# A change to a kernel

A Trainium2 kernel in Tile for eight cores. Each change is traced through the code before it is run; then its result is given, and at the end why.

## The inputs

From the reference program:

~~~python
kernel_name = 'mk_prb_d1_jaxref_r4_0041d0'
~~~

The reference program's inputs, by name, type and shape, before any split over the cores:

~~~text
L0_attn_x: bfloat16 [4, 2048, 256]
L0_attn_w_q: bfloat16 [256, 256]
L0_attn_w_k: bfloat16 [256, 256]
L0_attn_w_v: bfloat16 [256, 256]
L0_attn_w_o: bfloat16 [256, 256]
L0_ffn_weight: bfloat16 [256, 256]
L0_ffn_bias: bfloat16 [256]
L0_ffn_delta_w: bfloat16 [256, 8]
L0_ffn_delta_act: bfloat16 [1]
~~~

## The kernel

This version passes the check below.

~~~python
import math
import concourse.bass as bass
import concourse.tile as tile
from concourse import mybir
F32 = mybir.dt.float32
BF16 = mybir.dt.bfloat16
I16 = mybir.dt.int16
I32 = mybir.dt.int32
ALU = mybir.AluOpType
ACTF = mybir.ActivationFunctionType
AX = mybir.AxisListType
N_CORES = 8
HEADS, HD, D = 16, 16, 256
OWN = 1024
NKT = 16
NPAIR = 8
LN2 = math.log(2.0)
QSCALE = 0.25 * 128.0 / LN2
EXP_SCALE = LN2 / 128.0
MARGIN = 70.0
SHIFTS = (0, 43, 85)
Y_BIAS = 16045.7606
D_KTS = (1, 4, 7, 10, 13)
GROUPS5 = (((0, 2), 1), ((3, 5), 4), ((6, 8), 7), ((9, 11), 10), ((12, 14, 15), 13))
def input_shard_spec():
    return {"L0_attn_x": (("core_a", "core_b"), None, None)}
def kernel(tc, ins, outs):
    nc = tc.nc
    out = outs[0]
    xf = ins["L0_attn_x"][:, :, :].flatten_outer_dims()
    pid = nc.sync.partition_id()
    cst = tc.alloc_tile_pool(name="cst", bufs=1)
    wrk = tc.alloc_tile_pool(name="wrk", bufs=3)
    pp = tc.alloc_tile_pool(name="pp", bufs=11)
    pd = tc.alloc_tile_pool(name="pd", bufs=4)
    ps_a = tc.alloc_tile_pool(name="ps_a", bufs=2, space=bass.MemoryType.PSUM)
    ps_d = tc.alloc_tile_pool(name="ps_d", bufs=3, space=bass.MemoryType.PSUM)
    ps_o = tc.alloc_tile_pool(name="ps_o", bufs=1, space=bass.MemoryType.PSUM)
    pools = [ps_o, ps_d, ps_a, pd, pp, wrk, cst]
    nc.scalar.preload_act_table_set("natural_log_exp_and_others")
    def misc_ps(shape, dtype=F32):
        return ps_d.tile(shape, dtype, tag="d", name="misc")
    def big_ps(shape):
        return ps_a.tile(shape, F32, tag="a", name="big")
    x_sb = cst.tile([128, 16, D], BF16, name="x_sb")
    own0 = nc.sync.snap((pid % 2) * OWN)
    oth0 = nc.sync.snap(OWN - (pid % 2) * OWN)
    for g in range(4):
        base = own0 if g < 2 else oth0
        rows = xf[bass.ds(base + (g % 2) * 512, 512), :]
        nc.sync.dma_start(
            out=x_sb[:, g * 4 : g * 4 + 4, :],
            in_=rows.rearrange("(t p) d -> p t d", p=128),
        )
    wraw = {}
    for nm in ("w_k", "w_q", "w_v", "w_o"):
        t = cst.tile([128, 2, D], BF16, name=nm)
        nc.scalar.dma_start(out=t[:], in_=ins["L0_attn_" + nm][:, :].rearrange("(c p) i -> p c i", p=128))
        wraw[nm] = t
    wf_raw = cst.tile([128, 2, D], BF16, name="wf_raw")
    nc.gpsimd.dma_start(out=wf_raw[:], in_=ins["L0_ffn_weight"][:, :].rearrange("(c p) i -> p c i", p=128))
    dw = cst.tile([128, 2, 8], BF16, name="dw")
    nc.gpsimd.dma_start(out=dw[:], in_=ins["L0_ffn_delta_w"][:, :].rearrange("(c p) i -> p c i", p=128))
    bias_sb = cst.tile([1, D], BF16, name="bias_sb")
    nc.gpsimd.dma_start(out=bias_sb[:], in_=ins["L0_ffn_bias"][:].rearrange("(a i) -> a i", a=1))
    da = cst.tile([128, 1], BF16, name="da")
    nc.gpsimd.dma_start(out=da[:], in_=ins["L0_ffn_delta_act"][:].rearrange("(a i) -> a i", a=1).to_broadcast([128, 1]))
    ones_f = cst.tile([128, 128], F32, name="ones_f")
    nc.gpsimd.memset(ones_f[:], 1.0)
    id_f = cst.tile([128, 128], F32, name="id_f")
    nc.gpsimd.affine_select(out=id_f[:], in_=ones_f[:], compare_op=ALU.is_equal, fill=0.0, base=0,
                            pattern=[[-1, 128]], channel_multiplier=1)
    ident = cst.tile([128, 128], BF16, name="ident")
    nc.vector.tensor_copy(ident[:], id_f[:])
    eps_t = cst.tile([128, 1], F32, name="eps_t")
    nc.gpsimd.memset(eps_t[:], 1e-5)
    tiny_t = cst.tile([128, 1], F32, name="tiny_t")
    nc.gpsimd.memset(tiny_t[:], 1e-18)
    ones512 = cst.tile([128, 512], BF16, name="ones512")
    nc.gpsimd.memset(ones512[:], 1.0)
    e_k = cst.tile([128, 64], BF16, name="e_k")
    nc.gpsimd.memset(e_k[:], 0.0)
    nc.gpsimd.memset(e_k[0:1, 16:17], 1.0)
    nc.gpsimd.memset(e_k[0:1, 48:49], 1.0)
    sel = cst.tile([128, 2, 17], BF16, name="sel")
    for j in range(2):
        nc.vector.tensor_add(sel[:, j, :], ident[:, 32 * j : 32 * j + 17], ident[:, 64 + 32 * j : 64 + 32 * j + 17])
    v_sb = cst.tile([128, NKT, HEADS, 32], BF16, name="v_sb")
    nc.gpsimd.memset(v_sb[:], 1.0)
    wqt = cst.tile([128, 2, HEADS, 32], BF16, name="wqt")
    wkt = cst.tile([128, 2, HEADS, 32], BF16, name="wkt")
    nc.gpsimd.memset(wqt[:], 0.0)
    nc.gpsimd.memset(wkt[:], 0.0)
    cpl = cst.tile([128, 8, HEADS, 32], BF16, name="cpl")
    nc.gpsimd.memset(cpl[:], 0.0)
    mv = cst.tile([128, 16, 2], F32, name="mv")
    rstd = cst.tile([128, 16], F32, name="rstd")
    nbias = cst.tile([128, 16], F32, name="nbias")
    xt = cst.tile([128, 2, 2048], BF16, name="xt")
    def layernorm(g):
        for t in range(4 * g, 4 * g + 4):
            st = wrk.tile([128, 6], F32, tag="bn", name="st")
            nc.vector.bn_stats(st[:], x_sb[:, t, :])
            nc.vector.bn_aggr(mv[:, t, :], st[:])
        sl = slice(4 * g, 4 * g + 4)
        lnv = wrk.tile([128, 4], F32, tag="lnv", name="lnv")
        nc.scalar.activation(lnv[:], mv[:, sl, 1], ACTF.Ln, bias=eps_t[:])
        nc.scalar.activation(rstd[:, sl], lnv[:], ACTF.Exp, scale=-0.5)
        nc.vector.scalar_tensor_tensor(nbias[:, sl], mv[:, sl, 0], -1.0, rstd[:, sl], op0=ALU.mult, op1=ALU.mult)
        xn_bf = wrk.tile([128, 4, D], BF16, tag="xn", name="xn_bf", bufs=2)
        for t in range(4 * g, 4 * g + 4):
            nc.vector.tensor_scalar(xn_bf[:, t - 4 * g, :], x_sb[:, t, :], rstd[:, t : t + 1], nbias[:, t : t + 1],
                                    op0=ALU.mult, op1=ALU.add)
        for fc in range(2):
            tp = misc_ps([128, 512], BF16)
            for i in range(4):
                nc.tensor.transpose(tp[:, i * 128 : (i + 1) * 128],
                                    xn_bf[:, i, fc * 128 : (fc + 1) * 128], ident[:])
            nc.scalar.copy(xt[:, fc, g * 512 : (g + 1) * 512], tp[:])
    def transpose_w(src):
        tp = misc_ps([128, 2, D], BF16)
        for fc in range(2):
            for c in range(2):
                nc.tensor.transpose(tp[:, fc, c * 128 : (c + 1) * 128], src[:, c, fc * 128 : (fc + 1) * 128], ident[:])
        return tp
    def pad_heads(dst, tp):
        for fc in range(2):
            nc.vector.tensor_copy(dst[:, fc, :, 0:16], tp[:, fc, :].rearrange("p (h d) -> p h d", h=HEADS))
    pad_heads(wkt, transpose_w(wraw["w_k"]))
    pad_heads(wqt, transpose_w(wraw["w_q"]))
    def simple_t(nm):
        t = cst.tile([128, 2, D], BF16, name=nm + "t")
        nc.vector.tensor_copy(t[:], transpose_w(wraw[nm])[:])
        return t
    wqf = simple_t("w_q")
    wkf = simple_t("w_k")
    wvt = simple_t("w_v")
    for g in range(4):
        layernorm(g)
    k2 = cst.tile([128, HEADS, 16], F32, name="k2")
    q2 = cst.tile([128, 8, HEADS], F32, name="q2")
    def norms2(wt, t, dst):
        ps = misc_ps([128, D])
        for fc in range(2):
            nc.tensor.matmul(ps[:], lhsT=xt[:, fc, t * 128 : (t + 1) * 128], rhs=wt[:, fc, :], start=fc == 0, stop=fc == 1)
        sq = wrk.tile([128, D], F32, tag="sq", name="sq")
        nc.scalar.activation(sq[:], ps[:], ACTF.Square)
        nc.vector.tensor_reduce(dst, sq[:].rearrange("p (h d) -> p h d", h=HEADS), axis=AX.X, op=ALU.add)
    def shifts():
        kmx = cst.tile([128, HEADS], F32, name="kmx")
        nc.vector.tensor_reduce(kmx[:], k2[:], axis=AX.X, op=ALU.max)
        tp = misc_ps([16, 128])
        nc.tensor.transpose(tp[:], kmx[:], id_f[:])
        km1 = cst.tile([16, 1], F32, name="km1")
        nc.vector.tensor_reduce(km1[:], tp[:], axis=AX.X, op=ALU.max)
        kd = cst.tile([16, 16], F32, name="kd")
        nc.vector.tensor_scalar_mul(kd[:], id_f[0:16, 0:16], km1[:])
        kb = misc_ps([128, 16])
        nc.tensor.matmul(kb[:], lhsT=ones_f[0:16, :], rhs=kd[:], start=True, stop=True)
        lnk = cst.tile([128, HEADS], F32, name="lnk")
        nc.scalar.activation(lnk[:], kb[:], ACTF.Ln, bias=tiny_t[:])
        lnq = cst.tile([128, 8, HEADS], F32, name="lnq")
        nc.scalar.activation(lnq[:], q2[:], ACTF.Ln, bias=tiny_t[:])
        nc.vector.tensor_add(lnq[:], lnq[:], lnk[:].unsqueeze(1).to_broadcast([128, 8, HEADS]))
        nc.scalar.activation(lnq[:], lnq[:], ACTF.Exp, scale=0.5)
        nc.vector.tensor_scalar(cpl[:, :, :, 16], lnq[:], -1.0, 4.0 * MARGIN, op0=ALU.mult, op1=ALU.add)
    for t in range(16):
        norms2(wkf, t, k2[:, :, t])
        if t < 8:
            norms2(wqf, t, q2[:, t, :])
    qts, kts = [], []
    for p in range(NPAIR):
        qts.append(cst.tile([128, OWN], BF16, name=f"qt{p}"))
        kts.append(cst.tile([128, OWN], BF16, name=f"kt{p}"))
    xt_kt = xt[:].rearrange("p f (a b t) -> p f a b t", b=2, t=128)
    def proj_k(p):
        ps = big_ps([128, 2, 512])
        for m in range(2):
            for fc in range(2):
                for c in range(2):
                    nc.tensor.matmul(ps[64 * c : 64 * c + 64, m, :],
                                     lhsT=wkt[:, fc, 2 * p : 2 * p + 2, :].rearrange("p h d -> p (h d)"),
                                     rhs=xt_kt[:, fc, 4 * m : 4 * m + 4, c, :], start=fc == 0, stop=False)
            for c in range(2):
                nc.tensor.matmul(ps[64 * c : 64 * c + 64, m, :], lhsT=e_k[:], rhs=ones512[:], start=False, stop=True)
        nc.scalar.copy(kts[p][:], ps[:].rearrange("p a b -> p (a b)"))
    def proj_q(p, qb, eng):
        ps = misc_ps([128, 512])
        for fc in range(2):
            for c in range(2):
                o = ps[64 * c : 64 * c + 64, :]
                nc.tensor.matmul(o, lhsT=wqt[:, fc, 2 * p : 2 * p + 2, :].rearrange("p h d -> p (h d)"),
                                 rhs=xt[:, fc, qb * 512 : (qb + 1) * 512], start=fc == 0, stop=fc == 1)
            if fc == 1:
                continue
            for t in range(4):
                for c in range(2):
                    o = ps[64 * c : 64 * c + 64, :]
                    nc.tensor.matmul(o[:, t * 128 : (t + 1) * 128],
                                     lhsT=cpl[:, qb * 4 + t, 2 * p : 2 * p + 2, :].rearrange("p h d -> p (h d)"),
                                     rhs=ident[:], start=False, stop=False)
        dst = qts[p][:, qb * 512 : (qb + 1) * 512]
        if eng == "act":
            nc.scalar.mul(dst, ps[:], QSCALE)
        else:
            nc.vector.tensor_scalar_mul(dst, ps[:], QSCALE)
    def proj_v(k4):
        ps = big_ps([128, 4, D])
        for i in range(4):
            kt = 4 * k4 + i
            for fc in range(2):
                nc.tensor.matmul(ps[:, i, :], lhsT=xt[:, fc, kt * 128 : (kt + 1) * 128], rhs=wvt[:, fc, :],
                                 start=fc == 0, stop=fc == 1)
        src = ps[:].rearrange("p k (h d) -> p (k h) d", h=HEADS)
        dst = v_sb[:, 4 * k4 : 4 * k4 + 4, :, 0:16].rearrange("p k h d -> p (k h) d")
        nc.scalar.copy(dst, src)
    v_x = cst.tile([128, len(D_KTS), 2, HEADS, 32], BF16, name="v_x")
    def scaled_v(i):
        for z in range(2):
            nc.gpsimd.tensor_scalar(v_x[:, i, z, :, :], v_sb[:, D_KTS[i], :, :], 2.0 ** (-SHIFTS[z + 1] / 128.0), 0.0,
                                    op0=ALU.mult, op1=ALU.add)
    for k in range(4):
        proj_v(k)
    for i in range(len(D_KTS)):
        scaled_v(i)
    for p in range(NPAIR):
        proj_k(p)
    shifts()
    proj_q(0, 0, "dve")
    wot = simple_t("w_o")
    def fp4_quant(xs, dst_q, n):
        mg = wrk.tile([128, n], I32, tag="mg", name="mg", bufs=1)
        nc.vector.tensor_single_scalar(mg[:], xs.bitcast(I32), 0x7F800000, op=ALU.bitwise_and)
        mgf = wrk.tile([128, n], F32, tag="mgf", name="mgf", bufs=1)
        nc.vector.tensor_scalar(mgf[:], mg[:].bitcast(F32), 1.0, 1.5 * 2.0**22, op0=ALU.max, op1=ALU.mult)
        nc.gpsimd.tensor_add(xs, xs, mgf[:])
        nc.gpsimd.tensor_sub(dst_q, xs, mgf[:])
        yield
        yield
    def block_scale(src3, nb, scale_out, inv_out, fac):
        am = wrk.tile([128, nb], F32, tag="am", name="am")
        nc.vector.tensor_reduce(am[:], src3, axis=AX.X, op=ALU.max, apply_absolute_value=True)
        nc.vector.tensor_scalar_max(am[:], am[:], 1e-30)
        ei = wrk.tile([128, nb], I32, tag="ei", name="ei")
        nc.vector.tensor_single_scalar(ei[:], am[:].bitcast(I32), 0x7F800000, op=ALU.bitwise_and)
        nc.vector.tensor_scalar_mul(scale_out, ei[:].bitcast(F32), 0.25)
        sf = wrk.tile([128, nb], F32, tag="sf", name="sf")
        if fac is None:
            nc.vector.tensor_copy(sf[:], scale_out)
        elif fac.shape[-1] == 1:
            nc.vector.tensor_scalar_mul(sf[:], scale_out, fac)
        else:
            nc.vector.tensor_mul(sf[:], scale_out, fac)
        nc.vector.reciprocal(inv_out, sf[:])
        return sf
    def exp2_tanh(dst, src, n):
        a = wrk.tile([128, n], F32, tag="et", name="et")
        nc.scalar.activation(a[:], src, ACTF.Exp, scale=8.0)
        nc.vector.tensor_scalar_add(a[:], a[:], 1.0)
        nc.vector.reciprocal(a[:], a[:])
        nc.vector.tensor_scalar(a[:], a[:], -LN2, 0.5 * LN2, op0=ALU.mult, op1=ALU.add)
        nc.scalar.activation(dst, a[:], ACTF.Exp)
    fac_a = cst.tile([128, 1], F32, name="fac_a")
    exp2_tanh(fac_a[:], da[:], 1)
    fac_w = cst.tile([128, 16], F32, name="fac_w")
    exp2_tanh(fac_w[:], dw[:].rearrange("p c b -> p (c b)"), 16)
    wfq = cst.tile([128, 2, D], BF16, name="wfq")
    wft = cst.tile([128, 2, D], BF16, name="wft")
    def ffn_weight():
        n = 2 * D
        w32 = wrk.tile([128, n], F32, tag="xs", name="w32", bufs=2)
        src3 = wf_raw[:].rearrange("p c (b k) -> p (c b) k", k=32)
        sc = wrk.tile([128, 16], F32, tag="sc", name="sc")
        inv = wrk.tile([128, 16], F32, tag="inv", name="inv")
        sf = block_scale(src3, 16, sc[:], inv[:], fac_w[:])
        nc.vector.tensor_scalar_mul(sf[:], sf[:], fac_a[:])
        w3 = w32[:].rearrange("p (b k) -> p b k", k=32)
        nc.gpsimd.tensor_mul(w3, src3, inv[:].unsqueeze(2).to_broadcast([128, 16, 32]))
        nc.gpsimd.tensor_scalar(w32[:], w32[:], 6.0, -6.0, op0=ALU.min, op1=ALU.max)
        yield
        yield
        yield
        q = wrk.tile([128, n], F32, tag="q", name="q", bufs=2)
        yield from fp4_quant(w32[:], q[:], n)
        nc.gpsimd.tensor_mul(wfq[:].rearrange("p c (b k) -> p (c b) k", k=32), q[:].rearrange("p (b k) -> p b k", k=32),
                             sf[:].unsqueeze(2).to_broadcast([128, 16, 32]))
        yield
        yield
        yield
        nc.vector.tensor_copy(wft[:], transpose_w(wfq)[:])
        yield
    xq_t = cst.tile([128, 2, OWN], BF16, name="xq_t")
    def ffn_act(t2):
        n = 2 * D
        xs = wrk.tile([128, n], F32, tag="xs", name="xs", bufs=2)
        for i in range(2):
            t = 2 * t2 + i
            nc.gpsimd.tensor_scalar(xs[:, i * D : (i + 1) * D], x_sb[:, t, :], rstd[:, t : t + 1], nbias[:, t : t + 1],
                                    op0=ALU.mult, op1=ALU.add)
        yield
        x3 = xs[:].rearrange("p (b k) -> p b k", k=32)
        sc = wrk.tile([128, 16], F32, tag="sc", name="sc")
        inv = wrk.tile([128, 16], F32, tag="inv", name="inv")
        block_scale(x3, 16, sc[:], inv[:], fac_a[:])
        nc.gpsimd.tensor_mul(x3, x3, inv[:].unsqueeze(2).to_broadcast([128, 16, 32]))
        nc.gpsimd.tensor_scalar(xs[:], xs[:], 6.0, -6.0, op0=ALU.min, op1=ALU.max)
        yield
        yield
        yield
        q = wrk.tile([128, n], F32, tag="q", name="q", bufs=2)
        yield from fp4_quant(xs[:], q[:], n)
        xq = wrk.tile([128, n], BF16, tag="xq", name="xq", bufs=2)
        nc.gpsimd.tensor_mul(xq[:].rearrange("p (b k) -> p b k", k=32), q[:].rearrange("p (b k) -> p b k", k=32),
                             sc[:].unsqueeze(2).to_broadcast([128, 16, 32]))
        yield
        yield
        tp = misc_ps([128, 2, D], BF16)
        for fc in range(2):
            for i in range(2):
                nc.tensor.transpose(tp[:, fc, i * 128 : (i + 1) * 128],
                                    xq[:, i * D + fc * 128 : i * D + (fc + 1) * 128], ident[:])
        nc.vector.tensor_copy(xq_t[:, :, t2 * D : (t2 + 1) * D], tp[:])
        yield
    recips = cst.tile([128, 16, 4, 2], F32, name="recips")
    lsum = cst.tile([128, 16, 4, 2], F32, name="lsum")
    attn = [cst.tile([128, 4, D], BF16, name=f"attn{qb}") for qb in range(2)]
    def qk(ps_ap, qb, p, kt, j):
        c, i = kt % 2, kt // 2
        r = slice(64 * c + 32 * j, 64 * c + 32 * j + 32)
        nc.tensor.matmul(ps_ap, lhsT=kts[p][r, i * 128 : (i + 1) * 128],
                         rhs=qts[p][r, qb * 512 : (qb + 1) * 512], start=True, stop=True)
    class Group:
        def __init__(self, qb, p, akts, dkt, first, last):
            self.qb, self.p, self.akts, self.dkt, self.first, self.last = qb, p, akts, dkt, first, last
            self.pa, self.pd = [], None
    groups = []
    for b in range(16):
        gl = GROUPS5
        for gi, (ak, dk) in enumerate(gl):
            groups.append(Group(b // NPAIR, b % NPAIR, ak, dk, gi == 0, gi == len(gl) - 1))
    steps = [(g, a) for g in range(len(groups)) for a in range(len(groups[g].akts))]
    a_ps, d_ps = {}, {}
    o_tiles = {}
    def emit_qk_a(s):
        g, a = steps[s]
        G = groups[g]
        t = ps_a.tile([128, 2, 512], F32, tag="a", name="s_a")
        a_ps[s] = t
        for j in range(2):
            qk(t[:, j, :], G.qb, G.p, G.akts[a], j)
        if a < 2:
            t = ps_d.tile([128, 512], F32, tag="d", name="s_d")
            d_ps[s] = t
            qk(t[:], G.qb, G.p, G.dkt, a)
    def emit_exp(s):
        g, a = steps[s]
        G = groups[g]
        pt = pp.tile([128, 2, 512], BF16, tag="p", name="pt")
        nc.scalar.activation(pt[:], a_ps.pop(s)[:], ACTF.Exp, scale=EXP_SCALE)
        blk = G.qb * NPAIR + G.p
        pv_queue.append((s + 1, blk, v_sb[:, G.akts[a]], pt[:]))
        if a < 2:
            if a == 0:
                G.pd = [pd.tile([128, 2, 512], I16, tag=f"y{z}", name=f"y{z}") for z in range(3)]
            y = G.pd
            nc.vector.tensor_scalar(y[0][:, a, :], d_ps.pop(s)[:], Y_BIAS, 0.0, op0=ALU.add, op1=ALU.max)
            if a == 1:
                nc.vector.tensor_single_scalar(y[1][:], y[0][:], SHIFTS[1], op=ALU.add)
                nc.gpsimd.tensor_scalar(y[2][:], y[0][:], 1.0, float(SHIFTS[2]), op0=ALU.mult, op1=ALU.add)
                d = D_KTS.index(G.dkt)
                for z, lag in enumerate((1, 2, 4)):
                    v = v_sb[:, G.dkt] if z == 0 else v_x[:, d, z - 1]
                    pv_queue.append((s + lag, blk, v, y[z][:].bitcast(BF16)))
    pv_queue = []
    pv_state = {"blk": 0, "done": 0}
    def emit_pv(s):
        blk = pv_state["blk"]
        qb, p = blk // NPAIR, blk % NPAIR
        total = NKT + 2 * len(D_KTS)
        ready = [x for x in pv_queue if x[0] <= s and x[1] == blk]
        n = 4 if len(ready) >= 4 else 2
        if len(ready) < 2:
            return False
        if blk not in o_tiles:
            o_tiles[blk] = ps_o.tile([128, 512], F32, tag="o", name="o_acc")
        o = o_tiles[blk]
        for k, x in enumerate(ready[:n]):
            pv_queue.remove(x)
            c = k % 2
            for j in range(2):
                r = slice(32 * (2 * c + j), 32 * (2 * c + j) + 32)
                nc.tensor.matmul(o[r, :], lhsT=x[2][:, 2 * p + j, :], rhs=x[3][:, j, :],
                                 start=pv_state["done"] < 2, stop=pv_state["done"] >= total - 2)
            pv_state["done"] += 1
        if pv_state["done"] < total:
            return False
        pv_state["blk"], pv_state["done"] = blk + 1, 0
        return True
    def norm_copy(qb, p):
        o = o_tiles.pop(qb * NPAIR + p)
        osb = wrk.tile([128, 512], BF16, tag="osb", name="osb", bufs=2)
        nc.vector.tensor_copy(osb[:], o[:])
        return osb
    def norm_rest(qb, p, osb):
        nt = misc_ps([128, 4, 2, 17])
        for c in range(4):
            nc.tensor.matmul(nt[:, c, :, :].rearrange("p a b -> p (a b)"), lhsT=osb[:, c * 128 : (c + 1) * 128],
                             rhs=sel[:].rearrange("p a b -> p (a b)"), start=True, stop=True)
        rc = recips[:, qb * 8 + p, :, :]
        ls = lsum[:, qb * 8 + p, :, :]
        nc.vector.tensor_scalar_max(ls, nt[:, :, :, 16], 1e-36)
        nc.vector.reciprocal(rc, ls)
        nc.vector.tensor_mul(
            attn[qb][:, :, 2 * p * HD : (2 * p + 2) * HD].rearrange("p c (a b) -> p c a b", a=2),
            nt[:, :, :, 0:16], rc.unsqueeze(3).to_broadcast([128, 4, 2, 16]))
    every = [cst.tile([128, N_CORES, 4, D], BF16, name="every")] * 2
    mine = [cst.tile([128, 4, D], BF16, name=f"mine{qb}") for qb in range(2)]
    out_v = out[:, :, :].flatten_outer_dims().rearrange("(r q c p) d -> q p r c d", r=N_CORES, q=2, c=4, p=128)
    def out_tile(qb, c):
        tp = misc_ps([128, 2, 128], BF16)
        for fc in range(2):
            nc.tensor.transpose(tp[:, fc, :], attn[qb][:, c, fc * 128 : (fc + 1) * 128], ident[:])
        at = wrk.tile([128, 2, 128], BF16, tag="at", name="at")
        nc.vector.tensor_copy(at[:], tp[:])
        yield
        tok = slice((qb * 4 + c) * 128, (qb * 4 + c + 1) * 128)
        ps = misc_ps([128, D])
        for fc in range(2):
            nc.tensor.matmul(ps[:], lhsT=xq_t[:, fc, tok], rhs=wft[:, fc, :], start=fc == 0, stop=False)
        nc.tensor.matmul(ps[:], lhsT=ones512[0:1, 0:128], rhs=bias_sb[:], start=False, stop=False)
        for fc in range(2):
            nc.tensor.matmul(ps[:], lhsT=at[:, fc, :], rhs=wot[:, fc, :], start=False, stop=fc == 1)
        nc.vector.tensor_add(mine[qb][:, c, :], ps[:], x_sb[:, qb * 4 + c, :])
        yield
    def send(qb):
        with tc.collective(replica_groups=[list(range(N_CORES))], shared_outs=[every[qb][:]], sems=1) as cc:
            (recv,) = cc.sems
            inc = cc.remote_dma_broadcast_einops(
                every[qb][:].rearrange("p r c d -> p r (c d)"), mine[qb][:].rearrange("p c d -> p (c d)"),
                remote_sem=recv, repeat="R p f -> S p R f")
            cc.wait_inc(recv, inc, acquire=[every[qb][:]])
        for r in range(N_CORES):
            nc.sync.dma_start(out=out_v[qb][:, r, :, :], in_=every[qb][:, r, :, :])
    norm_done = [False]
    def side_work():
        yield from ffn_weight()
        for t2 in range(4):
            yield from ffn_act(t2)
        while not norm_done[0]:
            yield
        for c in range(4):
            yield from out_tile(0, c)
            yield
        send(0)
        while True:
            yield
    side = side_work()
    E = mybir.EngineType
    ns = len(steps)
    with tc.manual_schedule(engines={E.PE, E.Activation, E.DVE}):
        emit_qk_a(0)
        finished = None
        for s in range(ns + 8):
            if s + 1 < ns:
                emit_qk_a(s + 1)
            if s < ns:
                emit_exp(s)
            if finished is not None:
                blk, s0, osb = finished
                qb, p = blk // NPAIR, blk % NPAIR
                if s == s0 + 1:
                    finished = (blk, s0, norm_copy(qb, p))
                    continue
                if s == s0 + 3:
                    norm_rest(qb, p, osb)
                    norm_done[0] = blk >= NPAIR - 1
                    finished = None
            if emit_pv(s):
                finished = (pv_state["blk"] - 1, s, None)
            if s >= ns:
                continue
            g, a = steps[s]
            blk = groups[g].qb * NPAIR + groups[g].p
            if groups[g].first and a == 0 and blk < 15:
                proj_q((blk + 1) % NPAIR, (blk + 1) // NPAIR, "dve")
            elif finished is None:
                next(side)
        assert not pv_queue and finished is None
        for c in range(4):
            for _ in out_tile(1, c):
                pass
    send(1)
    for pl in pools:
        pl.release()
~~~

## The check

Each version is built for the chip and then run in the instruction-level simulator with its race detector on. The run must end, and the outputs must be finite and agree with the reference within bounds. A version can fail by a data race, a semaphore race, a deadlock, NaN or inf, wrong values, a read of memory that it has not written, or a refusal by the build. The simulator fills memory that was never written with NaN and refuses most reads of bytes that still belong to an earlier tile. Tile gives a tile its slot at its first write; tiles of one tag take their slots in the order in which the code first writes them, while other ready work may be reordered; a deadlock over slots is found when the kernel is built.

## Change 1, to the kernel above

~~~diff
--- before.py
+++ after.py
@@ -199,11 +199,13 @@
                     nc.tensor.matmul(o[:, t * 128 : (t + 1) * 128],
                                      lhsT=cpl[:, qb * 4 + t, 2 * p : 2 * p + 2, :].rearrange("p h d -> p (h d)"),
                                      rhs=ident[:], start=False, stop=False)
+            yield
         dst = qts[p][:, qb * 512 : (qb + 1) * 512]
         if eng == "act":
             nc.scalar.mul(dst, ps[:], QSCALE)
         else:
             nc.vector.tensor_scalar_mul(dst, ps[:], QSCALE)
+        yield
     def proj_v(k4):
         ps = big_ps([128, 4, D])
         for i in range(4):
@@ -226,7 +228,8 @@
     for p in range(NPAIR):
         proj_k(p)
     shifts()
-    proj_q(0, 0, "dve")
+    for _ in proj_q(0, 0, "dve"):
+        pass
     wot = simple_t("w_o")
     def fp4_quant(xs, dst_q, n):
         mg = wrk.tile([128, n], I32, tag="mg", name="mg", bufs=1)
@@ -378,8 +381,8 @@
         qb, p = blk // NPAIR, blk % NPAIR
         total = NKT + 2 * len(D_KTS)
         ready = [x for x in pv_queue if x[0] <= s and x[1] == blk]
-        n = 4 if len(ready) >= 4 else 2
-        if len(ready) < 2:
+        n = min(len(ready) // 2 * 2, 4)
+        if n < min(4, total - pv_state["done"]):
             return False
         if blk not in o_tiles:
             o_tiles[blk] = ps_o.tile([128, 512], F32, tag="o", name="o_acc")
@@ -459,6 +462,7 @@
     ns = len(steps)
     with tc.manual_schedule(engines={E.PE, E.Activation, E.DVE}):
         emit_qk_a(0)
+        proj = None
         finished = None
         for s in range(ns + 8):
             if s + 1 < ns:
@@ -475,6 +479,7 @@
                     norm_rest(qb, p, osb)
                     norm_done[0] = blk >= NPAIR - 1
                     finished = None
+            before = len(pv_queue)
             if emit_pv(s):
                 finished = (pv_state["blk"] - 1, s, None)
             if s >= ns:
@@ -482,8 +487,12 @@
             g, a = steps[s]
             blk = groups[g].qb * NPAIR + groups[g].p
             if groups[g].first and a == 0 and blk < 15:
-                proj_q((blk + 1) % NPAIR, (blk + 1) // NPAIR, "dve")
-            elif finished is None:
+                proj = proj_q((blk + 1) % NPAIR, (blk + 1) // NPAIR, "dve")
+            if len(pv_queue) < before or finished is not None:
+                continue
+            if proj is not None and next(proj, "end") == "end":
+                proj = None
+            if proj is None:
                 next(side)
         assert not pv_queue and finished is None
         for c in range(4):
~~~

### Trace

1. Hunks in order.
 - `proj_q` becomes a generator. It yields after its fc=0 matmuls and again after the write to `qts`; its tile has tag "d" (3 PSUM slots).
 - The call `proj_q(0, 0, "dve")` is drained by a loop.
 - `emit_pv` takes `min(len(ready) // 2 * 2, 4)` items and refuses fewer than `min(4, total - done)`; it touches tags "o", "p" and "y".
 - `proj = None` is new, and `before = len(pv_queue)` is taken ahead of `emit_pv`.
 - The tail of the loop starts `proj`. It skips the rest when PV took items or `finished` is set, otherwise advances `proj`, and calls `next(side)` only when `proj is None`.

2. How many resumptions does `proj_q` need? At fc=0 it issues the matmuls and reaches `yield`. At fc=1 the `continue` skips that yield, the loop ends, `dst` is written and the second `yield` follows. So call 1 is the first half, call 2 the second half with evacuation, and call 3 returns "end". The drained call before the loop writes `qts[0][:, 0:512]` in full. Both yields lie in the printed body, so `proj_q` is a generator everywhere, and both of its call sites were changed.

3. Are PV items conserved? A block has 2+2+2+2+3 = 11 steps and 11 `pt` items, plus 5 groups with three `y` items: 26 = `NKT + 2 * len(D_KTS)`. With t counted from the block's first step, `pt` items come ready at 1..11. The `y` items come at 2,3,5; 4,5,7; 6,7,9; 8,9,11; 10,11,13. Cumulative counts for t=1..13 are 1,3,5,7,10,12,15,17,20,22,25,25,26.

4. Block 0 by hand.
 - t=3: 5 ready, take 4. t=4: 3 left, n=2 < 4, refused. t=5: 6 ready, done=8. t=6: 4 ready, done=12.
 - t=7: 3, refused. t=8: done=16. t=9: done=20. t=10: 2, refused.
 - t=11: 5 ready, done=24. t=12: 1, so n=0, refused. t=13: 2, and min(4, 2)=2, done=26.
 Every take has even size, so `c = k % 2` still alternates and `done < 2` starts each column half once. `finished` is set at s=13.

5. A middle block. The previous block ends at the new block's k=2. At k=3 `norm_copy` runs and the iteration continues. At k=4 there are 7 ready, and 4 are taken. At k=5 `norm_rest` clears `finished` and 6 are ready (done=8). k=6 takes done to 12, k=7 refuses with 3, k=8 and k=9 take to 16 and 20, k=10 refuses with 2. In the next block k=0 takes to 24, k=1 refuses, k=2 finishes. The pattern repeats every 11 steps. The `continue` falls on k=3, so the `proj` start at k=0 is never skipped. Block 15 ends at s=165+13=178 and its norm at s=181, inside `ns + 8 = 184`, so the assertion holds.

6. Is `qts` ready for the next block? In block 0, k=0 and k=1 have no PV, so the projection's two halves run there. In blocks 1 to 14, `proj` is made at k=0, where PV took items, so nothing advances. k=1 is the first half, k=2 to k=6 are blocked by PV or `finished`, and k=7 is the second half. The next block's first `emit_qk_a` comes in iteration k=10. `qts` is written at k=7, and no unfinished `proj` is overwritten.

7. Does the paused "d" tile starve the three slots? It stays live from k=1 to k=7, while `emit_qk_a` and `norm_rest` write seven other "d" tiles. With slots drawn from a free pool, two remain. At iteration k the PE writes `s_d` for k+1 while `s_d` for k awaits a DVE read that depends only on matmuls already queued. `nt` at k=5 needs `s_d`(k=5) released by a read emitted earlier in that iteration. `s_d`(k=7) needs a release that DVE reaches without further PE work. No cycle forms on that allocation. A strict ring would block, but the printed lines do not show one. The fc=0 partial sums rest in their own bank; as the Trainium skill states, a `first_mm` clears bits only in its own bank and quadrants, so the interleaved matmuls elsewhere do not disturb them.

8. PV backlog against 11 "p" slots: the largest backlog of ready items is about seven at k=4, of both kinds, plus unready late `y2` items. The `pt` tiles held stay below 11, and a `y2` group holds at most about three of 4 slots. This closes.

9. How often does `side` now run? `next(side)` needs a step with no PV, no `finished`, and `proj is None`.
 - Block 0: k=2 ("end", then side), 4, 7, 10: four calls.
 - Blocks 1 to 14: k=1 and k=7 go to `proj`; k=10 returns "end" and calls side: one each, 14 in all.
 - Block 15: no projection, so k=1, 7, 10: three calls. Iterations with s >= ns `continue` earlier.
 The total is 21.

10. How many does `side` need? `ffn_weight` yields 3+2+3+1 = 9 times. Each `ffn_act` yields 1+3+2+2+1 = 9, four times: 36. After `norm_done`, four `out_tile`s with an extra yield give 12, and one further call reaches `send(0)`. That is at least 58 calls against 21.

11. Where does the work stop? Calls 1 to 9 finish `ffn_weight`, so `wft` is written. Calls 10 to 18 finish `ffn_act(0)`, writing `xq_t[:, :, 0:256]`. Calls 19 to 21 lie inside `ffn_act(1)`. The copy `nc.vector.tensor_copy(xq_t[:, :, t2 * D : (t2 + 1) * D], tp[:])` never runs for t2 = 1, 2, 3.

12. Who reads those bytes? After the loop, `for _ in out_tile(1, c)` runs regardless, with `tok = slice((qb * 4 + c) * 128, ...)`: columns 512 to 1023. `nc.tensor.matmul(ps[:], lhsT=xq_t[:, fc, tok], ...)` reads columns whose only writers were `ffn_act(2)` and `ffn_act(3)`, so these bytes were never written. Further, `out_tile(0, c)` and `send(0)` never execute, so `mine[0]` stays empty and the q=0 rows of `out` receive nothing.

13. Weighing: PV order, projection timing and slots seem to hold. The starvation of `side` is fixed in Python at build time and holds on every schedule. The first thing met should be the TensorE read of unwritten `xq_t` columns in `out_tile(1, 0)`; the same fault may instead be reported as NaN in the result, and the unwritten half of `out` would fail too. The forecast is a read of memory never written, with NaN as the nearest alternative and a slot deadlock a distant one.

Verdict before the run: it reads memory that it has not written, or goes out of bounds (chance of passing: 3 in 100).

### Result

The version read memory that it had not written, or went out of bounds.

~~~text
concourse.bass_interp.WorkerFailure: Worker process crashed during simulation: 2 (exit code 1), 3 (exit code 1), 4 (exit code 1), 5 (exit code 1), 6 (exit code 1), 7 (exit code 1), 8 (exit code 1)
Worker 2 raised RuntimeError: Attempt to read data for sbuf tensor xq_t_716 (id: 113) accessed memory that's uninitialized
(The other workers' errors are in this exception's `raised`, and on stderr.)
~~~

## Trying a fix

Steps 9 to 12 of the trace found this fault. The message names `xq_t_716`, the tile `xq_t` whose columns 512 to 1023 `out_tile(1, c)` reads, against 21 `next(side)` calls where 58 are needed. A repair must give `side` the steps where PV takes items or `proj` merely waits.

~~~diff
--- before.py
+++ after.py
@@ -489,10 +489,11 @@
             if groups[g].first and a == 0 and blk < 15:
                 proj = proj_q((blk + 1) % NPAIR, (blk + 1) // NPAIR, "dve")
-            if len(pv_queue) < before or finished is not None:
+            if finished is not None:
                 continue
-            if proj is not None and next(proj, "end") == "end":
+            if proj is not None and len(pv_queue) == before:
+                if next(proj, "end") != "end":
+                    continue
                 proj = None
-            if proj is None:
-                next(side)
+            next(side)
         assert not pv_queue and finished is None
         for c in range(4):
~~~

Calls of `side` become 9 in block 0, 6 in each of blocks 1 to 14, and 8 in block 15: 101. `ffn_act` ends at call 45, `norm_done` opens before call 53, and call 65 reaches `send(0)` in block 10. The new risk is a `side` tile beside the paused projection: with one `s_d` that makes three "d" tiles, exactly the slots, each transient one read before the next is written. A hidden fault in the output half remains possible. Chance of passing: 88 in 100.

The patched version passed the check.

The patch cures the fault: the run confirms that `xq_t` is written before it is read, and the q=0 half of `out` agrees. The patched version was not run on a chip. It gives up keeping side work off PV steps and out of the projection's pause. "A repair must give `side` the steps" is too strong: a bounded drain of `side` before `out_tile(1, c)` would also complete it by the code (not run).

## Why change 1 failed

The rule that decides is that no byte is read before something wrote it; it comes from the check's text and the message. Before the change `elif finished is None:` protected these lines, since it advanced `side` without asking whether PV had taken items or a projection was paused.

By the code a chip is harmed too: the matmul in `out_tile(1, c)` would use leftover bytes, and the `out` rows for q=0 are never sent (not run).

The trace in hindsight. The forecast was right, and steps 9 to 12 decided it. Recounting gives the same numbers, including 11 steps and 26 items a block, and seven other "d" tiles during the pause.

Step 7 rested on how Tile hands out slots, which the printed lines do not show; the failing run reached simulation, so the build found no deadlock there, and the patched version, with side tiles added beside the paused one, passed as well. The second fault named in step 12, `send(0)` never issued, is absent from the patched version, which by the code reaches it at call 65 of 101.

To carry over. When a change adds conditions to the one place that advances a generator of background work, count the advances over the whole loop against the yields it needs, and check which code after the loop reads its results without asking whether it finished.
